# Graph attention layers, global attention and gated experts over 6250 nodes

A Trainium2 kernel in raw Bass, and a series of changes to it. Each change is traced through the code, then its result is given.

In `blocks` the kernel goes over `NCH` = 25 chunks of 256 nodes and builds the first gather table together with the sums of the global attention. For each chunk SyncE fetches `xb`, VectorE and GpSimd normalise it into `xn`, TensorE transposes it into the PSUM tensor `turn`, and ScalarE copies `turn` to `xnT` and, through Relu, to `hT`. TensorE then multiplies `xnT` into `ps_k` and `hT` into `ps_row` and `ps_sd`; ScalarE and VectorE turn `ps_k` into `k2r` and `k4`, which `sums` accumulates in `ps_kx`, and `rows` moves `ps_row` and `ps_sd` out. VectorE, ScalarE and TensorE each have their own `step`, and counting semaphores order the engines, some of them raised in advance: `xn` and `kx` by 2, `row` and `k2r` by 1. After the last chunk TensorE reuses `ps_k`, `ps_row[0]` and `turn` for closing transposes and products, and further functions handle edge softmax, the second layer and the experts.

## The inputs

The reference program's inputs, by name, type and shape:

~~~text
x: float32 [6250, 256]
src: int32 [106250]
dst: int32 [106250]
edge_attr_16: float32 [106250, 16]
L0_gnn_W1: float32 [256, 256]
L0_gnn_att_src1: float32 [8, 32]
L0_gnn_att_dst1: float32 [8, 32]
L0_gnn_W_e1: float32 [16, 256]
L0_gnn_att_e1: float32 [8, 32]
L0_gnn_b1: float32 [256]
L0_gnn_W2: float32 [256, 256]
L0_gnn_att_src2: float32 [8, 32]
L0_gnn_att_dst2: float32 [8, 32]
L0_gnn_W_e2: float32 [16, 256]
L0_gnn_att_e2: float32 [8, 32]
L0_gnn_b2: float32 [256]
L0_mix_W_qkv: float32 [256, 768]
L0_mix_b_qkv: float32 [768]
L0_mix_W_out: float32 [256, 256]
L0_mix_b_out: float32 [256]
L0_ffn_router_w1: float32 [256, 128]
L0_ffn_router_b1: float32 [128]
L0_ffn_router_w2: float32 [128, 6]
L0_ffn_router_b2: float32 [6]
L0_ffn_expert_w1: float32 [6, 256, 256]
L0_ffn_expert_b1: float32 [6, 256]
L0_ffn_expert_w2: float32 [6, 256, 256]
L0_ffn_expert_b2: float32 [6, 256]
L0_ffn_expert_w3: float32 [6, 256, 256]
L0_ffn_expert_b3: float32 [6, 256]
~~~

## The kernel

This version passes the check below. Parts that the changes do not touch are left out, as marked.

~~~python
from contextlib import ExitStack
import numpy as np
import concourse.bass as bass
from concourse import mybir
F32 = mybir.dt.float32
BF16 = mybir.dt.bfloat16
I32 = mybir.dt.int32
U32 = mybir.dt.uint32
ALU = mybir.AluOpType
ACT = mybir.ActivationFunctionType
AX = mybir.AxisListType
P = 128
N = 6250
E = 106250
F = 256
H = 8
C = F // H
D_EDGE = 16
NEXP = 6
NB = 50
NP = NB * P
GT = P // H
NG = -(-E // (P * GT))
T = NG * GT
EP = T * P
ROW = F + H
WIN = P + 1
BIG = 1e38
LN_EPS = 1e-5
EPS_DIV = 1e-7
EPS_NORM = 1e-12
CH = 2 * P
NCH = NP // CH
def ln_stats(nc, vec, x, stats, mv):
    nc.vector.bn_stats(stats, x)
    vec.drain()
    nc.vector.bn_aggr(mv, stats)
def build(nc, x, src_t, dst_t, dst_g, first_row, last_row, edge_b, W1, as1, ad1, We1, ae1, b1, W2, as2, ad2, We2,
          ae2, b2, Wqkv, bqkv, Wout, bout, rw1, rb1, rw2, rb2, ew1, eb1, ew2, eb2, ew3, eb3, out):
    with ExitStack() as top:
        def sb(name, shape, dt=F32, ctx=top):
            return ctx.enter_context(nc.sbuf_tensor(name, shape, dt))
        def pb(name, shape, ctx):
            return ctx.enter_context(nc.psum_tensor(name, shape, F32))
        def sem(name, ctx):
            return ctx.enter_context(nc.semaphore(name))
        table = [nc.dram_tensor(f"table{l}", (NP, ROW), F32).ap() for l in range(2)]
        score_dst = [nc.dram_tensor(f"score_dst{l}", (H, NP), F32).ap() for l in range(2)]
# ... lines 49 to 86 left out
        def tmp(name, shape, dt=F32):
            return sb(name, shape, dt, ctx)
# ... lines 89 to 123 left out
        def load(to, of):
            loads.append((to, of))
# ... lines 126 to 150 left out
        def _(sp):
            for to, of in loads:
                sp.dma_start(to, of).then_inc(s_in, 16)
# ... lines 154 to 231 left out
            for b in range(2):
                last = nc.tensor.matmul(mm1[:, 0:F], bvb[:, b, :], wo[:, b, :], start=(b == 0), stop=(b == 1))
            last.then_inc(s_mm, 1)
def blocks(nc, sb, pb, sem, v):
    ident, acc, wext, wdst, cst = v["ident"], v["acc"], v["wext"], v["wdst"], v["cst"]
    vw, kvw, x = v["vw"], v["kvw"], v["x"]
    table, score_dst = v["table"][0], v["score_dst"][0]
    with ExitStack() as ctx:
        def tmp(name, shape, dt=F32):
            return sb(name, shape, dt, ctx)
        wk = tmp("wk", [P, 2, F])
        bk = tmp("bk", [P, F])
        kmean = tmp("kmean", [P, 3])
        wvo = tmp("wvo", [P, 2, F])
        bvwk = tmp("bvwk", [1, F])
        bv2 = tmp("bv2", [P, 2])
        xb = tmp("xb", [P, 2, 2, F])
        xn = tmp("xn", [P, 2, 2, F + 1])
        stats = tmp("stats", [P, 2, 6])
        mv = tmp("mv", [P, 2, 2])
        rstd = tmp("rstd", [P, 2])
        epsb = tmp("epsb", [P, 2])
        xnT = tmp("xnT", [P, 2, 2 * P])
        hT = tmp("hT", [P, 2, 2 * P])
        row = tmp("row", [P, 2, 2, ROW])
        sd = tmp("sd", [H, NP])
        kc = tmp("kc", [P, 2, F])
        k2 = tmp("k2", [P, 2, F])
        k2r = tmp("k2r", [P, 2, 2, F])
        k4 = tmp("k4", [P, 2, 2, F])
        k2s = tmp("k2s", [P, 2])
        inv = tmp("inv", [P, 2])
        nmask = tmp("nmask", [P, NB])
        inode = tmp("inode", [P, NB], I32)
        ones = tmp("ones_b", [P, 1])
        norm = tmp("norm", [P, 2])
        kxs = tmp("kxs", [P, 2, F + 1])
        kxT = tmp("kxT", [P, 2, F])
        ksT = tmp("ksT", [1, F])
        turn = pb("turn", [P, 512], ctx)
        ps_row = [pb(f"ps_row{b}", [P, 512], ctx) for b in range(2)]
        ps_sd = pb("ps_sd", [P, 512], ctx)
        ps_k = pb("ps_k", [P, 512], ctx)
        ps_kx = [pb(f"ps_kx{a}", [P, 512], ctx) for a in range(2)]
        ps_end = pb("ps_end", [P, 512], ctx)
        names = ("w_in", "x0", "x1", "mv", "rstd", "xn", "turned", "copied", "row", "rowc", "k", "kc", "k2", "k2r",
                 "kx", "out0", "out1", "setup", "fin", "fins", "finp", "sdout", "mask")
        s = {n: sem("blk_" + n, ctx) for n in names}
        block = ctx.enter_context(nc.Block())
        @block.sync
        def _(sp):
            sp.dma_start(wk[:], v["Wqkv"][:, F:2 * F].rearrange("(a p) f -> p a f", p=P)).then_inc(s["w_in"], 16)
            sp.dma_start(bk[:], v["bqkv"].rearrange("(a f) -> a f", a=1)[:, F:2 * F].broadcast_to((P, F))).then_inc(s["w_in"], 16)
            for a in range(2):
                sp.dma_start(bv2[:, a:a + 1], v["bqkv"].rearrange("(a p b) -> a p b", p=P, b=1)[4 + a]).then_inc(s["w_in"], 16)
            sp.dma_start(wvo[:], v["Wout"].rearrange("(a p) f -> p a f", p=P)).then_inc(s["w_in"], 16)
            def fetch(n, q):
                sp.wait_ge(s["xn"], n + 1)
                sp.dma_start(xb[:, q], x[bass.ds(n * CH, CH), :].rearrange("(b p) f -> p b f", p=P)).then_inc(s[f"x{q}"], 16)
            with sp.Fori(0, NCH // 2) as i:
                fetch(2 * i, 0)
                fetch(2 * i + 1, 1)
            fetch(NCH - 1, 0)
            sp.wait_ge(s["rowc"], NCH)
            sp.dma_start(score_dst, sd[:]).then_inc(s["sdout"], 16)
            sp.wait_ge(s["sdout"], 16)
        @block.gpsimd
        def _(pool):
            nc.gpsimd.iota(inode[:], pattern=[[P, NB]], base=0, channel_multiplier=1).then_inc(s["mask"], 1)
            with pool.Fori(0, NCH) as n:
                pool.wait_ge(s["mv"], n + 1)
                nc.gpsimd.tensor_tensor(rstd[:], epsb[:], cst[:, 0:1].broadcast_to((P, 2)), ALU.pow).then_inc(s["rstd"], 1)
            pool.wait_ge(s["fin"], 1)
            nc.gpsimd.tensor_tensor(inv[:], norm[:], cst[:, 1:2].broadcast_to((P, 2)), ALU.pow).then_inc(s["finp"], 1)
        @block.vector
        def _(vec):
            vec.sem_inc(s["xn"], 2)
            nc.vector.memset(ones[:], 1.0)
            nc.vector.memset(xn[:, :, :, F:F + 1], 1.0)
            vec.wait_ge(s["mask"], 1)
            nc.vector.tensor_single_scalar(nmask[:], inode[:], N, ALU.is_lt)
            vec.wait_ge(s["w_in"], 80)
            nc.vector.tensor_reduce(kmean[:, 0:2], wk[:], AX.X, ALU.add)
            nc.vector.tensor_reduce(kmean[:, 2:3], bk[:], AX.X, ALU.add)
            vec.drain()
            nc.vector.tensor_single_scalar(kmean[:], kmean[:], 1.0 / F, ALU.mult)
            vec.drain()
            for a in range(2):
                nc.vector.tensor_scalar(wk[:, a, :], wk[:, a, :], kmean[:, a:a + 1], None, ALU.subtract)
            nc.vector.tensor_scalar(bk[:], bk[:], kmean[:, 2:3], None, ALU.subtract).then_inc(s["setup"], 1)
            vec.wait_ge(s["setup"], 1)
            def moments(q, h):
# ... lines 324 to 327 left out
                for b in range(2):
                    nc.vector.bn_aggr(mv[:, b, :], stats[:, b, :])
                vec.drain()
                nc.vector.tensor_single_scalar(epsb[:], mv[:, :, 1], LN_EPS, ALU.add).then_inc(s["mv"], 1)
            def normalise(n, q):
                vec.wait_ge(s["rstd"], n + 1)
                vec.wait_ge(s["kx"], n + 1)
                for b in range(2):
                    op = nc.vector.tensor_scalar(xn[:, q, b, 0:F], xb[:, q, b, :], mv[:, b, 0:1], rstd[:, b:b + 1],
                                                 ALU.subtract, ALU.mult)
                op.then_inc(s["xn"], 1)
            def centre(n):
                vec.wait_ge(s["k"], n + 1)
                nc.vector.tensor_tensor(kc[:], ps_k[:].rearrange("p (b f) -> p b f", b=2),
                                        bk[:].unsqueeze(1).broadcast_to((P, 2, F)), ALU.add).then_inc(s["kc"], 1)
            def keys(n, q):
                vec.wait_ge(s["k2"], n + 1)
                nc.vector.tensor_single_scalar(inv[:], k2s[:], EPS_DIV, ALU.add)
                vec.drain()
# ... lines 347 to 351 left out
                for b in range(2):
                    nc.vector.tensor_scalar(k2r[:, q, b, :], k2[:, b, :], inv[:, b:b + 1], None, ALU.mult)
                vec.drain()
                nc.vector.tensor_tensor(k4[:, q], k2r[:, q], k2r[:, q], ALU.mult).then_inc(s["k2r"], 1)
            def step(n, q, h, more=True):
                centre(n)
                if more:
                    moments(1 - q, h + q)
                keys(n, q)
                if more:
                    normalise(n + 1, 1 - q)
            moments(0, 0)
            normalise(0, 0)
            step(0, 0, 0)
            with vec.Fori(0, NCH // 2 - 1) as i:
                step(2 * i + 1, 1, i)
                step(2 * i + 2, 0, i + 1)
            step(NCH - 2, 1, NCH // 2 - 1)
            step(NCH - 1, 0, NCH // 2, more=False)
            vec.wait_ge(s["kx"], NCH + 2)
            for a in range(2):
                nc.vector.tensor_copy(norm[:, a:a + 1], ps_kx[a][:, F + 1:F + 2])
            vec.drain()
            nc.vector.sem_inc(s["fin"], 1)
            vec.wait_ge(s["finp"], 1)
            nc.vector.tensor_single_scalar(inv[:], inv[:], EPS_NORM, ALU.max)
            vec.drain()
            nc.vector.reciprocal(inv[:], inv[:])
            vec.drain()
            nc.vector.tensor_single_scalar(inv[:], inv[:], float(N) ** -0.5, ALU.mult)
            vec.drain()
            for a in range(2):
                op = nc.vector.tensor_scalar(kxs[:, a, :], ps_kx[a][:, 0:F + 1], inv[:, a:a + 1], None, ALU.mult)
            op.then_inc(s["fin"], 1)
            vec.wait_ge(s["fins"], 1)
            nc.vector.tensor_copy(kxT[:], ps_end[:].rearrange("p (b c) -> p b c", b=2))
            nc.vector.tensor_copy(ksT[:], ps_k[0:1, 0:F])
            nc.vector.tensor_copy(bvwk[:], ps_row[0][0:1, 0:F]).then_inc(s["fin"], 1)
            vec.wait_ge(s["fins"], 2)
            nc.vector.tensor_copy(kvw[:], turn[:].rearrange("p (a f) -> p a f", a=2))
        @block.scalar
        def _(act):
            def copies(n):
                act.wait_ge(s["turned"], n + 1)
                act.wait_ge(s["row"], n + 1)
                view = turn[:].rearrange("p (a n) -> p a n", a=2)
                nc.scalar.activation(xnT[:], view, ACT.Copy)
                nc.scalar.activation(hT[:], view, ACT.Relu).then_inc(s["copied"], 1)
            def squares(n):
                act.wait_ge(s["kc"], n + 1)
                act.wait_ge(s["k2r"], n + 1)
                for b in range(2):
                    op = nc.scalar.activation(k2[:, b, :], kc[:, b, :], ACT.Square, accum_out=k2s[:, b:b + 1])
                op.then_inc(s["k2"], 1)
            def rows(n, q, h):
                act.wait_ge(s["row"], n + 2)
                if not isinstance(h, int) or h > 0:
                    act.wait_ge(s[f"out{q}"], 16 * h)
                act.wait_ge(s["setup"], 1)
                for b in range(2):
                    nc.scalar.activation(row[:, q, b, :], ps_row[b][:, 0:ROW], ACT.Copy)
                nc.scalar.activation(sd[:, bass.ds(n * CH, CH)], ps_sd[0:H, 0:CH], ACT.Copy).then_inc(s["rowc"], 1)
                act.wait_ge(s["rowc"], n + 1)
                act.dma_start(table[bass.ds(n * CH, CH), :].rearrange("(b p) f -> p b f", p=P), row[:, q]
                              ).then_inc(s[f"out{q}"], 16)
            def step(n, q, h, more=True):
                squares(n)
                rows(n, q, h)
                if more:
                    copies(n + 1)
            act.sem_inc(s["k2r"], 1)
            copies(0)
            step(0, 0, 0)
            with act.Fori(0, NCH // 2 - 1) as i:
                step(2 * i + 1, 1, i)
                step(2 * i + 2, 0, i + 1)
            step(NCH - 2, 1, NCH // 2 - 1)
            step(NCH - 1, 0, NCH // 2, more=False)
            act.wait_ge(s["out0"], 16 * (NCH // 2 + 1))
            act.wait_ge(s["out1"], 16 * (NCH // 2))
        @block.tensor
        def _(pe):
            def turns(n, q):
                pe.wait_ge(s["xn"], n + 3)
                if not isinstance(n, int) or n > 0:
                    pe.wait_ge(s["copied"], n)
                for a in range(2):
                    for b in range(2):
                        op = nc.tensor.transpose(turn[:, a * CH + b * P:a * CH + b * P + P], xn[:, q, b, a * P:a * P + P], ident[:])
                op.then_inc(s["turned"], 1)
            def key_products(n):
                pe.wait_ge(s["copied"], n + 1)
                if not isinstance(n, int) or n > 0:
                    pe.wait_ge(s["kc"], n)
                for b in range(2):
                    for a in range(2):
                        op = nc.tensor.matmul(ps_k[:, b * F:b * F + F], xnT[:, a, b * P:b * P + P], wk[:, a, :],
                                              start=(a == 0), stop=(a == 1))
                op.then_inc(s["k"], 1)
            def row_products(n):
                if not isinstance(n, int) or n > 0:
                    pe.wait_ge(s["rowc"], n)
                for b in range(2):
                    for a in range(2):
                        nc.tensor.matmul(ps_row[b][:, 0:ROW], hT[:, a, b * P:b * P + P], wext[:, a, 0, :], start=(a == 0), stop=(a == 1))
                for a in range(2):
                    op = nc.tensor.matmul(ps_sd[0:H, 0:CH], wdst[:, a, 0, :], hT[:, a, :], start=(a == 0), stop=(a == 1))
                op.then_inc(s["row"], 1)
            def sums(n, q, first=False, end=False):
                pe.wait_ge(s["k2r"], n + 2)
                for b in range(2):
                    for a in range(2):
                        nc.tensor.matmul(ps_kx[a][:, 0:F + 1], k2r[:, q, b, a * P:a * P + P], xn[:, q, b, :],
                                         start=first and b == 0, stop=end and b == 1, skip_group_check=True)
                        op = nc.tensor.matmul(ps_kx[a][:, F + 1:F + 2], k4[:, q, b, a * P:a * P + P], ones[:], start=False,
                                              stop=end and b == 1, skip_group_check=True)
                op.then_inc(s["kx"], 1)
            def step(n, q, more=True, second=False):
                key_products(n)
                row_products(n)
                if not isinstance(n, int) or n > 0:
                    sums(n - 1, 1 - q, first=second)
                if more:
                    turns(n + 1, 1 - q)
            pe.sem_inc(s["kx"], 2)
            pe.sem_inc(s["row"], 1)
            pe.wait_ge(s["setup"], 1)
            turns(0, 0)
            step(0, 0)
            step(1, 1, second=True)
            step(2, 0)
            with pe.Fori(1, NCH // 2 - 1) as i:
                step(2 * i + 1, 1)
                step(2 * i + 2, 0)
            step(NCH - 2, 1)
            step(NCH - 1, 0, more=False)
            sums(NCH - 1, 0, end=True)
            pe.wait_ge(s["fin"], 2)
            pe.wait_ge(s["rowc"], NCH)
            for b in range(2):
                for a in range(2):
                    nc.tensor.transpose(ps_end[:, b * F + a * P:b * F + a * P + P], kxs[:, a, b * P:b * P + P], ident[:])
            for a in range(2):
                nc.tensor.transpose(ps_k[0:1, a * P:a * P + P], kxs[:, a, F:F + 1], ident[:])
            for b in range(2):
                op = nc.tensor.matmul(ps_row[0][0:1, 0:F], bv2[:, b:b + 1], wvo[:, b, :], start=(b == 0), stop=(b == 1))
            op.then_inc(s["fins"], 1)
            pe.wait_ge(s["fin"], 3)
            for a in range(2):
                for b in range(2):
                    nc.tensor.matmul(turn[:, a * F:a * F + F], kxT[:, b, a * P:a * P + P], vw[:, b, :],
                                     start=(b == 0), stop=False)
                op = nc.tensor.matmul(turn[:, a * F:a * F + F], ksT[:, a * P:a * P + P], bvwk[:], start=False, stop=True)
            op.then_inc(s["fins"], 1)
def edges(nc, sb, pb, sem, v):
    layer = v["layer"]
    ident, acc, sep, same, ends = v["ident"], v["acc"], v["sep"], v["same"], v["ends"]
    parts, src_sb, rel, islast = v["parts"], v["src_sb"], v["rel"], v["islast"]
    first_sb, row_iota, wedge = v["first_sb"], v["row_iota"], v["wedge"]
    table, score_dst = v["table"][layer], v["score_dst"][layer]
    with ExitStack() as ctx:
        def tmp(name, shape, dt=F32):
            return sb(f"e{layer}_{name}", shape, dt, ctx)
        idx = tmp("idx", [P, 2, GT], I32)
        rows = [tmp(f"rows{q}", [P, GT, ROW]) for q in range(2)]
        win = tmp("win", [P, 2, P])
        winT = tmp("winT", [P, 2, P])
        eattr = tmp("eattr", [P, 2, 2, P])
        hot = tmp("hot", [P, 2, GT, WIN])
        hotT = tmp("hotT", [P, 4, P])
        sepg = tmp("sepg", [P, P + 1], BF16)
        al = tmp("al", [P, P])
        lr = tmp("lr", [P, P])
        peak = tmp("peak", [P, P])
        seg = tmp("seg", [P, P])
        less = tmp("less", [P, P])
        ex = tmp("ex", [P, P])
        run = tmp("run", [P, P])
        tot = tmp("tot", [P, P])
        prob = tmp("prob", [P, P])
        msg = tmp("msg", [P, 4, F])
        ps_al = pb(f"e{layer}_ps_al", [P, 512], ctx)
        ps_pr = [pb(f"e{layer}_ps_pr{q}", [P, 512], ctx) for q in range(2)]
        ps_hot = pb(f"e{layer}_ps_hot", [P, 512], ctx)
        ps_sum = [pb(f"e{layer}_ps_sum{q}", [P, 2, F], ctx) for q in range(4)]
        names = ("idx", "rows0", "rows1", "win0", "win1", "eattr0", "eattr1", "hot", "winT", "winTc", "hotT", "hotTc",
                 "scores", "leaky", "turned", "less", "ex", "prob", "probT", "msg", "sum", "window", "taken")
        s = {n: sem(f"e{layer}_{n}", ctx) for n in names}
        s_on = sem(f"e{layer}_on", ctx)
        block = ctx.enter_context(nc.Block())
        def plain(eng):
            eng.wait_ge(s_on, 1)
# ... lines 544 to 558 left out
        def _(pool):
            pool.sem_inc(s_on, 1)
            def gather(g, q):
# ... lines 562 to 565 left out
                for k in range(GT):
# ... lines 567 to 570 left out
                    nc.gpsimd.indirect_dma_start(
                        out=rows[q][:, k, :], out_offset=None, in_=table,
                        in_offset=bass.IndirectOffsetOnAxis(ap=idx[:, q, k:k + 1], axis=0)).then_inc(s[f"rows{q}"], 16)
            with pool.Fori(0, NG // 2) as i:
                for q in range(2):
                    gather(2 * i + q, q)
        @block.vector
        def _(vec):
# ... lines 579 to 587 left out
            def message(g, q, k):
# ... lines 589 to 591 left out
                nc.vector.tensor_tensor(
                    msg[:, k % 4, :].rearrange("p (h c) -> p h c", c=C),
                    rows[q][:, k, 0:F].rearrange("p (h c) -> p h c", c=C),
                    ps_pr[q][:, H * k:H * k + H].unsqueeze(2).broadcast_to((P, H, C)), ALU.mult).then_inc(s["msg"], 1)
            def leaky(g, q, i):
                vec.wait_ge(s["scores"], g + 3)
                vec.wait_ge(s[f"rows{q}"], 256 * i + 256)
                nc.vector.tensor_tensor(al[:].rearrange("p (k h) -> p k h", h=H),
                                        ps_al[:, 0:P].rearrange("p (k h) -> p k h", h=H), rows[q][:, :, F:ROW], ALU.add)
                vec.drain()
                nc.vector.scalar_tensor_tensor(lr[:], al[:], 0.2, al[:], ALU.mult, ALU.max).then_inc(s["leaky"], 1)
            def highest(g):
                nc.vector.tensor_copy(sepg[:], sep[:, bass.ds(g, 1), :].rearrange("p a b -> p (a b)"))
                vec.drain()
                vec.wait_ge(s["turned"], g + 1)
                nc.vector.tensor_tensor_scan(peak[:], sepg[:, 0:P], ps_al[:, P:2 * P], -BIG, ALU.add, ALU.max)
                vec.drain()
            def less_highest(g):
                nc.vector.tensor_tensor_scan(seg[:, ::-1], sepg[:, 1:P + 1][:, ::-1], peak[:, ::-1], -BIG, ALU.add, ALU.max)
                vec.drain()
                nc.vector.tensor_tensor(less[:], ps_al[:, P:2 * P], seg[:], ALU.subtract).then_inc(s["less"], 1)
                nc.vector.tensor_copy(ends[:, bass.ds(g, 1), :, 0:1].rearrange("p a b c -> p (a b c)"), seg[:, 0:P:P - 1])
            def running(g):
                vec.wait_ge(s["ex"], g + 2)
                nc.vector.tensor_tensor_scan(run[:], same[:, bass.ds(g, 1), 0:P].rearrange("p a b -> p (a b)"), ex[:],
                                             0.0, ALU.mult, ALU.add)
                vec.drain()
# ... lines 619 to 624 left out
            def inverse():
                nc.vector.reciprocal(seg[:], run[:])
                vec.drain()
            def probability(g):
                if not isinstance(g, int) or g > 0:
                    vec.wait_ge(s["probT"], g)
                nc.vector.tensor_tensor(prob[:], ex[:], seg[:], ALU.mult).then_inc(s["prob"], 1)
            def step(g, q, i, softmax=True, ahead=True):
                n, p = g + 1, 1 - q
                for k in range(GT):
                    message(g, q, k)
                    if softmax and k == 1:
                        one_hots(n, p, 3)
                    if ahead and k == 5:
                        one_hots(g + 2, q, 0)
                    if softmax and k == 6:
                        leaky(n, p, i if p == 1 else i + 1)
                    if softmax and k == 7:
                        highest(n)
                    if softmax and k == 8:
                        less_highest(n)
                    if ahead and k == 9:
                        one_hots(g + 2, q, 1)
                    if softmax and k == 10:
                        running(n)
                    if softmax and k == 11:
                        whole(n)
                    if softmax and k == 12:
                        inverse()
                    if softmax and k == 13:
                        probability(n)
                    if ahead and k == 14:
                        one_hots(g + 2, q, 2)
# ... lines 658 to 676 left out
        def _(act):
            first = [act.alloc_register(f"e{layer}_act{k}") for k in range(GT)]
            def win_copy(g):
                act.wait_ge(s["winT"], g + 1)
                act.wait_ge(s["scores"], g + 2)
                nc.scalar.activation(winT[:, 0, :], ps_al[:, 2 * P:3 * P], ACT.Copy).then_inc(s["winTc"], 1)
            def hot_copy(g, r):
                act.wait_ge(s["hotT"], 4 * g + r + 1)
                nc.scalar.activation(hotT[:], ps_hot[:].rearrange("p (k e) -> p k e", k=4), ACT.Copy).then_inc(s["hotTc"], 1)
            def exps(g):
                act.wait_ge(s["less"], g + 1)
                nc.scalar.activation(ex[:], less[:], ACT.Exp).then_inc(s["ex"], 1)
            def window(g, k, at):
                act.wait_ge(s["window"], 16 * g + k + 1)
                act.wait_ge(s["sum"], 16 * g + 16 + k + 1)
                plain(act)
                nc.scalar.activation(acc[:, :, bass.ds(at[k], P)], ps_sum[k % 4][:, :, 0:P], ACT.Copy).then_inc(s["window"], 1)
                nc.scalar.activation(parts[:, bass.ds(g * GT + k, 1)].rearrange("p t a b -> p (t a) b"),
                                     ps_sum[k % 4][:, :, 0:P + 1:P], ACT.Copy).then_inc(s["taken"], 1)
            def step(g, q, softmax=True, ahead=True):
                act.reg_load(first, first_sb[0:1, bass.ds(g * GT, GT)])
                at = [act.snap(first[k], min_val=0, max_val=N) for k in range(GT)]
                for k in range(GT):
                    window(g, k, at)
                    if softmax and k == 1:
                        hot_copy(g + 1, 3)
                    if softmax and k == 8:
                        exps(g + 1)
                    if ahead and k == 8:
                        win_copy(g + 2)
                    if ahead and k in (5, 9, 14):
                        hot_copy(g + 2, {5: 0, 9: 1, 14: 2}[k])
# ... lines 709 to 724 left out
        def _(pe):
# ... lines 726 to 730 left out
            def turn_hot(g, q, r):
                pe.wait_ge(s["hot"], 4 * g + r + 1)
                for k in range(4):
                    op = nc.tensor.transpose(ps_hot[:, k * P:k * P + P], hot[:, q, 4 * r + k, 0:P], ident[:])
                op.then_inc(s["hotT"], 1)
# ... lines 736 to 750 left out
            def turn_alpha(g):
                pe.wait_ge(s["leaky"], g + 1)
                nc.tensor.transpose(ps_al[:, P:2 * P], lr[:], ident[:]).then_inc(s["turned"], 1)
            def turn_prob(g, q):
                pe.wait_ge(s["prob"], g + 1)
                nc.tensor.transpose(ps_pr[q][:, 0:P], prob[:], ident[:]).then_inc(s["probT"], 1)
# ... lines 757 to 763 left out
            def step(g, q, i, softmax=True, ahead=True):
                n, p, m, j = g + 1, 1 - q, g + 2, i + 1
                for k in range(GT):
                    total(g, q, k)
                    if softmax and k == 1:
                        turn_hot(n, p, 3)
                    if softmax and k == 2:
                        scores(n, p, 3, None)
                    if softmax and k == 6:
                        turn_alpha(n)
                    if ahead and k == 8:
                        turn_win(m, q, j)
                    if ahead and k in (9, 10, 15):
                        scores(m, q, {9: 0, 10: 1, 15: 2}[k], j)
                    if ahead and k in (5, 9, 14):
                        turn_hot(m, q, {5: 0, 9: 1, 14: 2}[k])
                    if softmax and k == 13:
                        turn_prob(n, p)
# ... lines 782 to 797 left out
def join(nc, sb, pb, sem, v):
    layer, acc, ends, parts = v["layer"], v["acc"], v["ends"], v["parts"]
    kmask, hsel, first_sb = v["kmask"], v["hsel"], v["first_sb"]
    L = 2 * T
    with ExitStack() as ctx:
        def tmp(name, shape, dt=F32):
            return sb(f"j{layer}_{name}", shape, dt, ctx)
# ... lines 805 to 820 left out
        def entries(t):
            return t.rearrange("p (g f k e) -> p f k g e", g=NG, f=per, k=4)
        def put_rows(eng, which):
            first = [eng.alloc_register(f"j{layer}_{which}_{k}") for k in range(8)]
            eng.wait_ge(s_total, 1)
            with eng.Fori(0, NG) as g:
                eng.reg_load(first, first_sb[0:1, bass.ds(g * GT + 8 * which, 8)])
                for k in range(8):
# ... lines 829 to 831 left out
                    if which:
                        nc.scalar.activation(to, of, ACT.Copy)
                    else:
                        nc.vector.tensor_copy(to, of)
# ... lines 836 to 850 left out
        def _(act):
            for half in range(2):
                act.wait_ge(s_w, half + 1)
                nc.scalar.activation(a[:], b[:], ACT.Exp).then_inc(s_exp, 1)
            put_rows(act, 1)
# ... lines 856 to 913 left out
def second_table(nc, sb, pb, sem, v):
    acc, wext, wdst, gbias = v["acc"], v["wext"], v["wdst"], v["gbias"]
    table, score_dst = v["table"][1], v["score_dst"][1]
    with ExitStack() as ctx:
        hT = sb("h2T", [P, 2, 2, P], F32, ctx)
        row = sb("row2", [P, 2, ROW], F32, ctx)
        sd = sb("sd2", [H, NP], F32, ctx)
        ps_row = [pb(f"ps2_row{q}", [P, 512], ctx) for q in range(2)]
        ps_sd = [pb(f"ps2_sd{q}", [P, 512], ctx) for q in range(2)]
        s_h, s_row, s_rowc, s_sdc, s_sd, s_on = (sem("t2_" + n, ctx) for n in ("h", "row", "rowc", "sdc", "sd", "on"))
        s_out = [sem(f"t2_out{q}", ctx) for q in range(2)]
        block = ctx.enter_context(nc.Block())
        @block.scalar
        def _(act):
            act.sem_inc(s_on, 1)
            with act.Fori(0, NB // 2) as i:
                for q in range(2):
# ... lines 931 to 933 left out
                    for a in range(2):
                        op = nc.scalar.activation(hT[:, q, a, :], acc[:, a, bass.ds(at * P, P)], ACT.Relu, bias=gbias[:, 0, a:a + 1])
                    op.then_inc(s_h, 1)
        @block.tensor
        def _(pe):
            pe.sem_inc(s_row, 2)
            with pe.Fori(0, NB // 2) as i:
                for q in range(2):
# ... lines 942 to 945 left out
                    for a in range(2):
                        nc.tensor.matmul(ps_row[q][:, 0:ROW], hT[:, q, a, :], wext[:, a, 1, :], start=(a == 0), stop=(a == 1))
                    for a in range(2):
                        op = nc.tensor.matmul(ps_sd[q][0:H, 0:P], wdst[:, a, 1, :], hT[:, q, a, :], start=(a == 0), stop=(a == 1))
                    op.then_inc(s_row, 1)
        @block.vector
        def _(vec):
            vec.sem_inc(s_rowc, 2)
            vec.sem_inc(s_sdc, 2)
            def rows(at, q, i):
                vec.wait_ge(s_row, at + 3)
                if i is not None:
                    vec.wait_ge(s_out[q], 16 * i)
                nc.vector.tensor_copy(row[:, q, :], ps_row[q][:, 0:ROW]).then_inc(s_rowc, 1)
                nc.vector.tensor_copy(sd[:, bass.ds(at * P, P)], ps_sd[q][0:H, 0:P]).then_inc(s_sdc, 1)
            rows(0, 0, None)
            rows(1, 1, None)
            with vec.Fori(1, NB // 2) as i:
                for q in range(2):
                    rows(2 * i + q, q, i)
        @block.sync
        def _(sp):
            with sp.Fori(0, NB // 2) as i:
                for q in range(2):
                    sp.wait_ge(s_rowc, 2 * i + q + 3)
                    sp.dma_start(table[bass.ds((2 * i + q) * P, P), :], row[:, q, :]).then_inc(s_out[q], 16)
            sp.wait_ge(s_sdc, NB + 2)
            sp.dma_start(score_dst, sd[:]).then_inc(s_sd, 16)
# ... lines 974 to 976 left out
def last(nc, sb, pb, sem, v):
# ... lines 978 to 980 left out
    with ExitStack() as ctx:
        def tmp(name, shape, dt=F32):
            return sb("l_" + name, shape, dt, ctx)
# ... lines 984 to 990 left out
        xb = tmp("xb", [P, 2, 2, F])
        xn = tmp("xn", [P, 2, F])
        base = tmp("base", [P, 2, F])
        stats = tmp("stats", [P, 2, 6])
        mv = tmp("mv", [P, 2, 2])
        eps = tmp("eps", [P, 2])
        rstd = tmp("rstd", [P, 2])
        xnT = tmp("xnT", [P, 2, CH])
        qc = tmp("qc", [P, 2, F])
        q2 = tmp("q2", [P, 2, F])
# ... lines 1001 to 1023 left out
        ps_o = [ps_o0, ps_o1]
        names = ("w_in", "x0", "x1", "out0", "out1", "eps", "rstd", "xn", "t", "tc", "g", "q", "qc", "qs", "qss", "qsr", "q2n",
                 "mix", "x2", "eps2", "rstd2", "yn", "rh", "rhc", "lg", "mx", "pe_", "gap", "ge", "gate", "gateT", "gateTc",
                 "b3", "init", "h1", "h1c", "h2", "h2c", "o", "oc", "base", "conv")
# ... lines 1028 to 1041 left out
        def _(sp):
            sp.dma_start(xb[:, 0], x[0:CH, :].rearrange("(b p) f -> p b f", p=P)).then_inc(s["x0"], 16)
            for to, of in loads:
                sp.dma_start(to, of).then_inc(s["w_in"], 16)
            def store(n, q, i):
                sp.wait_ge(s["oc"], NEXP * n + NEXP + 2)
                sp.dma_start(out[bass.ds(n * CH, CH), :].rearrange("(b p) f -> p b f", p=P), res[:, q]).then_inc(s[f"out{q}"], 16)
            def fetch(n, q):
                sp.wait_ge(s["base"], n)
                sp.dma_start(xb[:, q], x[bass.ds(n * CH, CH), :].rearrange("(b p) f -> p b f", p=P)).then_inc(s[f"x{q}"], 16)
            with sp.Fori(0, NCH // 2) as i:
                for q in range(2):
                    fetch(2 * i + q + 1, 1 - q)
                    store(2 * i + q, q, i)
            store(NCH - 1, 0, NCH // 2)
            sp.wait_ge(s["out0"], 16 * (NCH // 2 + 1))
            sp.wait_ge(s["out1"], 16 * (NCH // 2))
        @block.gpsimd
        def _(pool):
            pool.sem_inc(s_on, 1)
            def power(o, i_, e, wait, at, done):
                pool.wait_ge(s[wait], at)
                nc.gpsimd.tensor_tensor(o, i_, cst[:, e:e + 1].broadcast_to((P, 2)), ALU.pow).then_inc(s[done], 1)
            def both(n, q):
                power(rstd[:], eps[:], 0, "eps", n + 1, "rstd")
                pool.wait_ge(s["xn"], n + 1)
                pool.wait_ge(s["x2"], n + 1)
                nc.gpsimd.tensor_tensor(base[:], xb[:, q], xn[:], ALU.add)
                pool.drain()
                nc.gpsimd.tensor_tensor(base[:], base[:], bvw[:].unsqueeze(1).broadcast_to((P, 2, F)), ALU.add
                                        ).then_inc(s["base"], 1)
                power(qs[:, 4:6], qs[:, 2:4], 1, "qss", n + 1, "qsr")
                power(rstd[:], eps[:], 0, "eps2", n + 1, "rstd2")
            pool.sem_inc(s["base"], 1)
            both(0, 0)
            with pool.Fori(0, NCH // 2) as i:
                for q in range(2):
                    both(2 * i + q + 1, 1 - q)
        @block.vector
        def _(vec):
            def norm(src, to, n, e, r, done):
# ... lines 1083 to 1085 left out
                for b in range(2):
                    nc.vector.bn_aggr(mv[:, b, :], stats[:, b, :])
                vec.drain()
                nc.vector.tensor_single_scalar(eps[:], mv[:, :, 1], LN_EPS, ALU.add).then_inc(s[e], 1)
                vec.wait_ge(s[r], n + 1)
                for b in range(2):
                    op = nc.vector.tensor_scalar(to[:, b, :], src[:, b, :], mv[:, b, 0:1], rstd[:, b:b + 1], ALU.subtract, ALU.mult)
                op.then_inc(s[done], 1)
            def f0(n, q, i):
                vec.wait_ge(s[f"x{q}"], 16 * i + 16)
                vec.wait_ge(s["base"], n + 1)
                norm(xb[:, q], xn, n, "eps", "rstd", "xn")
            def f1a(n):
                vec.wait_ge(s["q"], n + 1)
                nc.vector.tensor_tensor(qc[:], ps_q[:].rearrange("p (b f) -> p b f", b=2),
                                        bq[:].unsqueeze(1).broadcast_to((P, 2, F)), ALU.add).then_inc(s["qc"], 1)
# ... lines 1102 to 1184 left out
            def step(n, q, i, more=True):
                m, p = n + 1, 1 - q
                f3(n, q)
                if more:
                    f0(m, p, i if q == 0 else i + 1)
                f4(n, q, None if isinstance(n, int) and n < 2 else i)
                for e in range(NEXP):
                    expert(n, q, e)
                    if more and e == 1:
                        f1a(m)
                        f1b(m)
                    if more and e == 3:
                        f2(m, p)
            nc.vector.memset(prob[:, :, NEXP:8], -1.0)
            vec.sem_inc(s["x2"], 1)
            vec.sem_inc(s["oc"], 2)
            vec.wait_ge(s["w_in"], 16 * len(loads))
            f0(0, 0, 0)
            f1a(0)
# ... lines 1204 to 1212 left out
        def _(act):
            def turned(n, k, to):
                act.wait_ge(s["t"], 3 * n + k + 1)
                nc.scalar.activation(to, ps_t[:].rearrange("p (a m) -> p a m", a=2), ACT.Copy).then_inc(s["tc"], 1)
            def g0(n):
                for a in range(2):
                    op = nc.scalar.activation(gT[:, a, :], acc[:, a, bass.ds(n * CH, CH)], ACT.Identity, bias=gbias[:, 1, a:a + 1])
                op.then_inc(s["g"], 1)
# ... lines 1221 to 1228 left out
            def g3(n):
                act.wait_ge(s["rh"], n + 1)
                nc.scalar.activation(rhT[:], ps_r[:, 0:CH], ACT.Relu, bias=rb1[:]).then_inc(s["rhc"], 1)
            def g4a(n):
                act.wait_ge(s["mx"], n + 1)
                nc.scalar.activation(prob[:, :, 0:NEXP], logit[:], ACT.Exp).then_inc(s["pe_"], 1)
            def g4b(n):
                act.wait_ge(s["gap"], n + 1)
                nc.scalar.activation(small[:, :, 4], small[:, :, 3], ACT.Exp).then_inc(s["ge"], 1)
            def g5(n):
                act.wait_ge(s["gateT"], n + 1)
                nc.scalar.activation(gateT[:], ps_r[0:NEXP, 0:CH], ACT.Copy).then_inc(s["gateTc"], 1)
            def hidden(n, e, m, ps, to, name):
                act.wait_ge(s[name], NEXP * n + e + 1)
# ... lines 1243 to 1247 left out
            def step(n, q, more=True):
                for e in range(NEXP):
                    hidden(n, e, 1, ps_h2, h2, "h2")
                    if e == 0:
                        g4a(n)
                    if more and e == 1:
                        g0(n + 1)
                    if more and e == 2:
                        turned(n + 1, 0, xnT[:])
                    if e + 1 < NEXP:
                        hidden(n, e + 1, 0, ps_h1, h1, "h1")
                    if e == 0:
                        g4b(n)
                    if e == 1:
                        g5(n)
                    if more and e == 2:
                        g1(n + 1)
                    if more and e == 3:
                        turned(n + 1, 1, q2T[:])
                    if more and e == 4:
                        turned(n + 1, 2, yT[:, 1 - q])
                if more:
                    hidden(n + 1, 0, 0, ps_h1, h1, "h1")
                    g3(n + 1)
            act.wait_ge(s["w_in"], 16 * len(loads))
            g0(0)
            turned(0, 0, xnT[:])
# ... lines 1275 to 1284 left out
        def _(pe):
# ... lines 1286 to 1290 left out
            def p0(n):
                pe.wait_ge(s["xn"], n + 1)
                pe.wait_ge(s["tc"], 3 * n + 1)
                turn(xn)
# ... lines 1295 to 1309 left out
            def turn_q2(n):
                pe.wait_ge(s["q2n"], n + 1)
                turn(q2n)
# ... lines 1313 to 1323 left out
            def turn_y(n):
                pe.wait_ge(s["yn"], n + 1)
                turn(yn)
            def router(n, q):
                for a in range(2):
                    op = nc.tensor.matmul(ps_r[:, 0:CH], rw1[:, a, :], yT[:, q, a, :], start=(a == 0), stop=(a == 1))
                op.then_inc(s["rh"], 1)
# ... lines 1331 to 1372 left out
            def step(n, q, more=True):
                for e in range(NEXP):
                    second(n, e)
                    if e == 0:
                        p3(n)
                    if more and e == 2:
                        p0(n + 1)
                    if more and e == 3:
                        conv(n + 1)
                    if e + 1 < NEXP:
                        first(n, q, e + 1)
                    elif more:
                        first(n + 1, 1 - q, 0)
                    if e == 1:
                        p4(n, q)
                    if more and e == 2:
                        p1(n + 1)
                    if more and e == 3:
                        turn_q2(n + 1)
                    third(n, e)
                    if e == 1:
                        p5(n)
                    if more and e == 3:
                        mix(n + 1)
                    if more and e == 4:
                        turn_y(n + 1)
                if more:
                    router(n + 1, 1 - q)
            pe.sem_inc(s["tc"], 1)
            pe.sem_inc(s["o"], 1)
            pe.wait_ge(s["w_in"], 16 * len(loads))
            p0(0)
            p1(0)
# ... lines 1406 to 1415 left out
INS = ["x", "src_t", "dst_t", "dst_g", "first_row", "last_row", "edge_b", "W1", "as1", "ad1", "We1", "ae1", "b1", "W2", "as2",
       "ad2", "We2", "ae2", "b2", "Wqkv", "bqkv", "Wout", "bout", "rw1", "rb1", "rw2", "rb2", "ew1", "eb1", "ew2", "eb2",
       "ew3", "eb3"]
def kernel(x, src, dst, edge_attr_16, **w):
# ... lines 1420 to 1443 left out
    for name in INS:
        a = np.ascontiguousarray(arrays[name])
        maps["in_" + name] = a
        args.append(nc.dram_tensor("in_" + name, a.shape, mybir.dt.from_np(a.dtype), kind="ExternalInput").ap())
    args.append(nc.dram_tensor("out_x", (NP, F), F32, kind="ExternalOutput").ap())
# ... lines 1449 to 1452 left out
~~~

## The check

Each version is built for the chip and then run in the instruction-level simulator with its race detector on. The run must end, and the outputs must be finite and agree with the reference within bounds. A version can fail by a data race (a PSUM bank conflict among them), a semaphore race, a deadlock, NaN or inf, wrong values, a read of memory that it has not written, or a refusal by the build. The simulator fills memory that was never written with NaN and refuses most reads of bytes that still belong to an earlier tile.

## Change 1, to the kernel above

~~~diff
--- before.py
+++ after.py
@@ -487,7 +487,6 @@
             step(NCH - 1, 0, more=False)
             sums(NCH - 1, 0, end=True)
             pe.wait_ge(s["fin"], 2)
-            pe.wait_ge(s["rowc"], NCH)
             for b in range(2):
                 for a in range(2):
                     nc.tensor.transpose(ps_end[:, b * F + a * P:b * F + a * P + P], kxs[:, a, b * P:b * P + P], ident[:])
~~~

The change removes the tensor engine's wait for `rowc` at `NCH` ahead of the closing transposes and matmuls of `blocks`. Two things are to be checked: whether the read of `ps_row[0]` in `rows(NCH - 1)` is over before the closing matmul writes `ps_row[0]`, and whether the read of `ps_k` in `centre(NCH - 1)` is over before the closing transposes write `ps_k`.

`rows(24)` on ScalarE copies `ps_row[0][:, 0:ROW]` on all 128 partitions, then `ps_row[1]`, then `ps_sd`, whose Copy raises `rowc` to 25. The closing matmul writes `ps_row[0][0:1, 0:F]`, partition 0 of the same 2 KiB bank. TensorE's last waits on `rowc`, `k2r` and `fin` ahead of that matmul are `rowc` at 24, which covers `rows(23)`, `k2r` at 26 in `sums(24)`, and `fin` at 2. `k2r` 26 comes from `keys(24)`, behind `squares(24)`, which ScalarE issues before `rows(24)`. `fin` comes from VectorE after `kx` 27 and `finp`. None of them follows `rows(24)`, which can itself still be held at `out0` 192.

`centre(24)` reads `ps_k` and raises `kc` to 25. `squares(24)` awaits that and raises `k2` to 25, `keys(24)` awaits that and raises `k2r` to 26, and `sums(24)` awaits that ahead of the transposes. This read is over.

The closing matmul can therefore write `ps_row[0]` while ScalarE reads it. The Trainium skill's PSUM page makes two engines on one bank and quadrant at once a collision error, with wrong data for the reader.

Verdict: it fails with a data race.

Result: the version failed with a data race.

~~~text
PsumBankConflict: PSUM bank conflict (core 0): PE WRITE(ps_row0) and the earlier Activation READ(ps_row0) both use PSUM bank 1, partitions 0-31, and nothing orders them: the earlier instruction is Activation instruction #197 and engine PE is only synchronized with Activation instructions through #196. Two engines may not access one 2048-byte PSUM bank within the same 32-partition quadrant at the same time, reads included and whether or not their bytes overlap (here partitions 0-127 on Activation and 0-0 on PE): the bank is one single-ported RAM per partition and the hardware does not arbitrate. On trn2 the NEFF runs to completion and NRT reports TRAINIUM_NC_ERROR_TYPE_PSUM_COLLISION (NRT_EXEC_COMPLETED_WITH_ERR, code 1004), a colliding read can return corrupted data and a colliding Activation or DVE write is mostly dropped; measured for every pairing of a PE write, an Activation read or write and a DVE read or write in one block, clean across quadrants and across banks. Order the two with a semaphore wait, or put them on different banks. (neuron-cc's scheduler fences such pairs, in a pass concourse does not run; Tile serializes the accesses to each PSUM bank.)
[cut]
~~~

## Change 2, to the kernel above

~~~diff
--- before.py
+++ after.py
@@ -274,7 +274,7 @@
         ps_k = pb("ps_k", [P, 512], ctx)
         ps_kx = [pb(f"ps_kx{a}", [P, 512], ctx) for a in range(2)]
         ps_end = pb("ps_end", [P, 512], ctx)
-        names = ("w_in", "x0", "x1", "mv", "rstd", "xn", "turned", "copied", "row", "rowc", "k", "kc", "k2", "k2r",
+        names = ("w_in", "x0", "x1", "mv", "rstd", "xn", "turned", "copied", "rectified", "row", "rowc", "k", "kc", "k2", "k2r",
                  "kx", "out0", "out1", "setup", "fin", "fins", "finp", "sdout", "mask")
         s = {n: sem("blk_" + n, ctx) for n in names}
         block = ctx.enter_context(nc.Block())
@@ -395,8 +395,8 @@
                 act.wait_ge(s["turned"], n + 1)
                 act.wait_ge(s["row"], n + 1)
                 view = turn[:].rearrange("p (a n) -> p a n", a=2)
-                nc.scalar.activation(xnT[:], view, ACT.Copy)
-                nc.scalar.activation(hT[:], view, ACT.Relu).then_inc(s["copied"], 1)
+                nc.scalar.activation(xnT[:], view, ACT.Copy).then_inc(s["copied"], 1)
+                nc.scalar.activation(hT[:], view, ACT.Relu).then_inc(s["rectified"], 1)
             def squares(n):
                 act.wait_ge(s["kc"], n + 1)
                 act.wait_ge(s["k2r"], n + 1)
@@ -416,9 +416,9 @@
                               ).then_inc(s[f"out{q}"], 16)
             def step(n, q, h, more=True):
                 squares(n)
-                rows(n, q, h)
                 if more:
                     copies(n + 1)
+                rows(n, q, h)
             act.sem_inc(s["k2r"], 1)
             copies(0)
             step(0, 0, 0)
@@ -434,7 +434,7 @@
             def turns(n, q):
                 pe.wait_ge(s["xn"], n + 3)
                 if not isinstance(n, int) or n > 0:
-                    pe.wait_ge(s["copied"], n)
+                    pe.wait_ge(s["rectified"], n)
                 for a in range(2):
                     for b in range(2):
                         op = nc.tensor.transpose(turn[:, a * CH + b * P:a * CH + b * P + P], xn[:, q, b, a * P:a * P + P], ident[:])
@@ -449,6 +449,7 @@
                                               start=(a == 0), stop=(a == 1))
                 op.then_inc(s["k"], 1)
             def row_products(n):
+                pe.wait_ge(s["rectified"], n + 1)
                 if not isinstance(n, int) or n > 0:
                     pe.wait_ge(s["rowc"], n)
                 for b in range(2):
~~~

The change signals the `xnT` copy by `copied` and the `hT` copy by a new `rectified`, adjusts the tensor engine's waits, and issues `copies(n + 1)` before `rows(n)`. Two things are to be checked: whether the `turned` and `row` counts `copies(n + 1)` awaits are reached without `rows(n)`, and whether `turn`, `xnT` and `hT` are overwritten only after their last reads.

ScalarE's `step(n)` now issues `squares(n)`, `copies(n + 1)`, `rows(n)`. `copies(n + 1)` awaits `row` at n + 2: one from `pe.sem_inc(s["row"], 1)` and one from each of `row_products(0)` to `row_products(n)`. The last awaits `rectified` n + 1 from `copies(n)` and `rowc` n from `rows(n - 1)`, both earlier on ScalarE. `turned` n + 2 comes from `turns(n + 1)`, which awaits `rectified` n + 1 and `xn` n + 4. That `xn` count ends with `normalise(n + 1)`, behind `kx` n + 2 from `sums(n - 1)` and behind `keys(n)`, which needs `squares(n)`. Neither chain contains `rows(n)`.

The Copy and Relu of `copies(n)` read `turn`. TensorE passes `copied` n + 1 in `key_products(n)` and `rectified` n + 1 in `turns(n + 1)` before overwriting it. `key_products(n)` is the last reader of `xnT`, `row_products(n)` of `hT`, and the latter's last matmul raises `row` to n + 2. The Trainium skill's TensorE page has matmuls complete in program order, so that count follows both reads. `ps_row` and `ps_sd` stay guarded, since `row_products(n + 1)` awaits `rowc` n + 1.

Verdict: it passes the check.

Result: the version passed the check.

## Change 3, on top of change 2

~~~diff
--- before.py
+++ after.py
@@ -434,7 +434,7 @@
             def turns(n, q):
                 pe.wait_ge(s["xn"], n + 3)
                 if not isinstance(n, int) or n > 0:
-                    pe.wait_ge(s["rectified"], n)
+                    pe.wait_ge(s["copied"], n)
                 for a in range(2):
                     for b in range(2):
                         op = nc.tensor.transpose(turn[:, a * CH + b * P:a * CH + b * P + P], xn[:, q, b, a * P:a * P + P], ident[:])
@@ -469,9 +469,9 @@
                 op.then_inc(s["kx"], 1)
             def step(n, q, more=True, second=False):
                 key_products(n)
-                row_products(n)
                 if not isinstance(n, int) or n > 0:
                     sums(n - 1, 1 - q, first=second)
+                row_products(n)
                 if more:
                     turns(n + 1, 1 - q)
             pe.sem_inc(s["kx"], 2)
~~~

The change makes `turns(n)` wait on `copied` in place of `rectified` and issues `sums(n - 1)` before `row_products(n)`. Two things are to be checked: whether the Relu in `copies(n)` has finished reading `turn` before `turns(n + 1)` overwrites it, and whether the `k2r` count that `sums(n - 1)` awaits is reached without `row_products(n)`.

In `copies(n)` the Copy raises `copied` to n + 1 and the Relu, which also reads `turn`, raises `rectified` to n + 1. `turns(n + 1)` now awaits the first alone. TensorE's `step(n)` runs `key_products(n)`, `sums(n - 1)`, `row_products(n)`, `turns(n + 1)`, and `row_products(n)` opens with `pe.wait_ge(s["rectified"], n + 1)`, under no condition, so at n = 0 as well. TensorE passes its waits in queue order and reaches `turns(n + 1)` only after that Relu has ended. The closing matmuls into `turn` stand behind the wait for 25 in `row_products(24)`.

`sums(n - 1)` awaits `k2r` at n + 1: one from `act.sem_inc(s["k2r"], 1)` and n from `keys(0)` to `keys(n - 1)`. VectorE issues `keys(n - 1)` ahead of `normalise(n)`, which lifts `xn` to n + 3. `turns(n)`, in TensorE's `step(n - 1)`, has awaited that count. Once TensorE is in `step(n)`, VectorE has passed every wait of `keys(n - 1)`, so the increment arrives without `row_products(n)`.

The exchanged calls share no written tensor: `sums` writes `ps_kx`, `row_products` writes `ps_row` and `ps_sd`.

Verdict: it passes the check.

Result: the version passed the check.
